# A change to a kernel

A Trainium2 kernel in raw Bass. Each change is traced through the code before it is run; then its result is given, and at the end why.

## The inputs

From the reference program:

~~~python
kernel_name = 'mk_flamingo_gated_d2_seqx_r4_42fb79'
~~~

The reference program's inputs, by name, type and shape:

~~~text
x: float32 [32, 128, 256]
ctx_1024: float32 [32, 128, 256]
fside_BxS2_0: float32 [32, 128]
g_xattn: float32 [2]
g_ffn: float32 [2]
L0_xattn_w_q: float32 [256, 256]
L0_xattn_b_q: float32 [256]
L0_xattn_w_k: float32 [256, 256]
L0_xattn_b_k: float32 [256]
L0_xattn_w_v: float32 [256, 256]
L0_xattn_b_v: float32 [256]
L0_xattn_w_o: float32 [256, 256]
L0_xattn_b_o: float32 [256]
L0_ffn_gamma: float32 [256]
L0_ffn_beta: float32 [256]
L0_ffn_Wg: float32 [8, 256]
L0_ffn_bg: float32 [8]
L0_ffn_W1: float32 [8, 1024, 256]
L0_ffn_b1: float32 [8, 1024]
L0_ffn_W2: float32 [8, 256, 1024]
L0_ffn_b2: float32 [8, 256]
L1_xattn_Wq: float32 [256, 256]
L1_xattn_Wk: float32 [256, 256]
L1_xattn_Wv: float32 [256, 256]
L1_xattn_Wo: float32 [256, 256]
L1_ffn_slot_query: float32 [1, 16, 256]
L1_ffn_d_Wq: float32 [256, 256]
L1_ffn_d_Wk: float32 [256, 256]
L1_ffn_d_Wv: float32 [256, 256]
L1_ffn_d_Wo: float32 [256, 256]
L1_ffn_d_bq: float32 [256]
L1_ffn_d_bk: float32 [256]
L1_ffn_d_bv: float32 [256]
L1_ffn_d_bo: float32 [256]
L1_ffn_c_Wq: float32 [256, 256]
L1_ffn_c_Wk: float32 [256, 256]
L1_ffn_c_Wv: float32 [256, 256]
L1_ffn_c_Wo: float32 [256, 256]
L1_ffn_c_bq: float32 [256]
L1_ffn_c_bk: float32 [256]
L1_ffn_c_bv: float32 [256]
L1_ffn_c_bo: float32 [256]
L1_ffn_e_ln_g: float32 [16, 256]
L1_ffn_e_ln_b: float32 [16, 256]
L1_ffn_e_W1: float32 [16, 256, 1024]
L1_ffn_e_b1: float32 [16, 1024]
L1_ffn_e_Wg: float32 [16, 256, 1024]
L1_ffn_e_bg: float32 [16, 1024]
L1_ffn_e_W2: float32 [16, 1024, 256]
L1_ffn_e_b2: float32 [16, 256]
~~~

## The kernel

This version passes the check below. Parts that the changes do not touch are left out, as marked.

~~~python
import itertools
from contextlib import ExitStack
import numpy as np
import concourse.bass as bass
from concourse import mybir
ALU = mybir.AluOpType
ACT = mybir.ActivationFunctionType
AX = mybir.AxisListType.X
F32 = mybir.dt.float32
I32 = mybir.dt.int32
U32 = mybir.dt.uint32
F32R = mybir.dt.float32r
BF16 = mybir.dt.bfloat16
P = 128
B, D, H = 32, 256, 16
DH = D // H
C = D // P
HC = H // C
G = 4
E0, F0 = 8, 1024
E1, F1, NS = 16, 1024, 16
# ... lines 22 to 30 left out
SPARE = SINGLES + 2
DUMP = E0 * ROWS_EACH
ARENA = 33776
EPS = 1e-5
QSCALE = 0.25
# ... lines 36 to 43 stand in the diff
    def at(self, item, step):
        if isinstance(item, int):
            item = min(item, self.items - 1)
        return item * len(self.steps) + (self.steps.index(step) + 1 + self.base)
def build(nc, a, out):
    ctx = ExitStack()
    with ctx:
# ... lines 51 to 54 left out
        def track(name, steps, items=B, base=0):
            return Track(sem(name), steps.split(), items, base)
        x_all = sb("x_all", [P, B + 1, D])
        w_at = nc.sbuf_base
        w_sb = sb("w_sb", [P, len(WEIGHTS), C, D])
        row_sb = sb("row_sb", [P, len(ROWS), D])
        col_sb = sb("col_sb", [P, len(COLS), C])
# ... lines 62 to 93 left out
        cv = {}
        at = 0
# ... lines 96 to 99 left out
        row = {n: row_sb[:, i] for i, n in enumerate(ROWS)}
        col = {n: col_sb[:, i] for i, n in enumerate(COLS)}
# ... lines 102 to 114 left out
        xT = carve(C, P)
# ... lines 116 to 132 left out
        xn = carve(3, D)
# ... lines 134 to 136 left out
        mv = carve(2, 2)
        rstd = carve(2, 2)
        rv = carve(2)
        rq = carve(2)
# ... lines 141 to 145 left out
        both = rounded("both_r", place[0], E0)
# ... lines 147 to 218 left out
        dVb = carve(2, D)
# ... lines 220 to 222 left out
        mk = carve(C, HC, NS)
# ... lines 224 to 289 left out
        ps = [psS[:, 0, :], psS[:, 1, :], psT[:, 0, :], psT[:, 1, :]]
# ... lines 291 to 298 left out
        scat = [sem("scat0"), sem("scat1")]
        def before(eng, s, value):
            if not isinstance(value, int) or value > 0:
                eng.wait_ge(s, value)
        def dma_at(i, u, n=1):
            return (i - u) * (8 * n) + 16 * n
# ... lines 305 to 312 left out
        def valid(i):
            return not isinstance(i, int) or 0 <= i < B
# ... lines 315 to 351 left out
            nc.vector.tensor_tensor(bvm[:, :, :], col["cbv"][:, :, None].to_broadcast([P, C, 2]),
                                    cv["parity"][:, None, :].to_broadcast([P, C, 2]), ALU.mult)
            nc.vector.tensor_scalar(nbeta[:, :], col["beta"], -1.0, None, ALU.mult)
# ... lines 355 to 357 left out
                nc.vector.tensor_scalar(xn_columns[:, C + c, :], ones[:, :], col["beta"][:, c:c + 1], None, ALU.mult)
                last = nc.vector.tensor_scalar(xn_columns[:, c, :], ones[:, :], col["bv0"][:, c:c + 1], None, ALU.mult)
# ... lines 360 to 364 left out
        def folded_rows(dve):
            dve.wait_ge(setup_p, 1)
            nc.vector.tensor_tensor(row["bo0"], ps[7][:, 0:D], row["bo0"], ALU.add).then_inc(setup_v, 1)
            nc.vector.tensor_tensor(bg_sb[:, :], ps[7][:, D:D + E0], bg_sb[:, :], ALU.add).then_inc(setup_v, 1)
            for c in range(C):
                nc.vector.tensor_scalar(wg_sb[:, c, :], wg_sb[:, c, :], col["gamma"][:, c:c + 1], None, ALU.mult)
            dve.wait_ge(setup_a, 1)
            nc.vector.tensor_scalar(row["cbo"], row["cbo"], tg[:, 3:4], None, ALU.mult)
            dve.wait_ge(setup_v, 5)
            nc.vector.tensor_scalar(row["bo0"], row["bo0"], tg[:, 0:1], None, ALU.mult).then_inc(setup_v, 1)
        def attention(L):
# ... lines 376 to 379 left out
            kv_p = track(n + "kv_p", "K V", B if A else B - STASH)
            pre_p = track(n + "pre_p", "xT Q")
# ... lines 382 to 384 left out
            av_p = track(n + "av_p", "av")
            o_p = track(n + "o_p", "avT aT O")
            kv_a = track(n + "kv_a", "K V")
            pre_a = track(n + "pre_a", "xT Q")
            ex_a = track(n + "ex_a", "a b")
            m_a = track(n + "m_a", "mT")
            av_a = track(n + "av_a", "av aT")
# ... lines 392 to 394 left out
            ln_g = track(n + "ln_g", "var rstd")
            if A:
# ... lines 397 to 402 left out
                n2_v = track(n + "n2_v", "stats mean rv xn grow shift res")
                n2_g = track(n + "n2_g", "rstd")
            else:
                ld_y = [sem(n + "ld_y0"), sem(n + "ld_y1")]
                mix_v = track(n + "mix_v", "y0 y1")
# ... lines 408 to 415 stand in the diff
                st_x = [sem(n + "st_x0"), sem(n + "st_x1")]
                end_g = track(n + "end_g", "x")
                x1_g = track(n + "x1_g", "hi lo")
                a1_last.update(ctx=ld_ctx, v=x2_v, o=out_v, m=m_a, s=s_p)
            steps = range(-2, B + 4 if A else B + 5)
# ... lines 421 to 435 left out
            def sync(sp):
                for k in steps:
                    if A and k == B - 1:
                        sp.wait_ge(kv_p.sem, kv_p.at(B - 1, "V"))
# ... lines 440 to 457 left out
                    if not A and valid(k - 4):
                        sp.wait_ge(end_g.sem, end_g.at(k - 4, "x"))
                        sp.dma_start(x_dram[k - 4], x_all[:, k - 3]).then_inc(st_x[k % 2], 16)
                    if A and valid(k + 4) and k + 4 >= 2:
                        before(sp, ln_v.sem, ln_v.at(k + 2, "stats"))
                        sp.dma_start(x_all[:, k + 5], a["x"][k + 4]).then_inc(ld_x[k % 2], 16)
                    if valid(k + 3) and k + 3 >= (2 if A else early + STASH):
                        i = k + 3
                        if A or i >= early + STASH + 2:
                            sp.wait_ge(kv_p.sem, kv_p.at(kv(k + 1), "V"))
                        else:
                            sp.wait_ge(kv_p.sem, kv_p.at(early - 1, "V"))
                        sp.dma_start(ctxT[:, i % 2].rearrange("p c t -> p (c t)"), a["ctxT"][i]).then_inc(ld_ctx[i % 2], 16)
                    if A and valid(k):
                        before(sp, zeroed[k % 2], dma_at(k - 2, k % 2) if k >= 2 else 0)
                        sp.dma_start(xs_dram[0:DUMP, :].rearrange("(e r) d -> r e d", e=E0)[k * P:(k + 1) * P],
                                     zero[:, None, :].to_broadcast([P, E0, D])).then_inc(zeroed[k % 2], 16)
# ... lines 475 to 477 left out
            def tensor(pe):
# ... lines 479 to 571 left out
                for k in steps:
# ... lines 573 to 578 left out
                    if valid(k - 2):
                        pe.wait_ge(av_a.sem, av_a.at(k - 2, "av"))
# ... lines 581 to 591 left out
                    if A and valid(k - 4):
                        pe.wait_ge(rk_v.sem, rk_v.at(k - 4, "both"))
                        before(pe, av_a.sem, av_a.at(k - 2, "av"))
# ... lines 595 to 597 left out
                    if not A and valid(k - 4):
                        pe.wait_ge(n4_v.sem, n4_v.at(k - 4, "xh"))
                        before(pe, av_a.sem, av_a.at(k - 2, "av"))
                        for c in range(C):
                            last = nc.tensor.transpose(ps[4][:, c * P:(c + 1) * P], xc[:, c * P:(c + 1) * P], cv["ident"])
                        last.then_inc(x1_p.sem, 1)
                    if valid(k + 1):
                        pe.wait_ge(ln_v.sem, ln_v.at(k + 1, "xh"))
                        before(pe, pre_a.sem, pre_a.at(k, "xT"))
# ... lines 607 to 613 stand in the diff
                                                       cv["ident"])
                        last.then_inc(pre_p.sem, 1)
                    if not A and valid(k - 2):
                        pe.wait_ge(out_v.sem, out_v.at(k - 2, "att"))
                        for c in range(C):
                            last = nc.tensor.transpose(ps[7][:, c * P:(c + 1) * P],
                                                       att[:, c * HC:(c + 1) * HC, :].rearrange("p h d -> p (h d)"), cv["ident"])
# ... lines 621 to 623 left out
                    if A and valid(k - 3):
                        pe.wait_ge(n2_v.sem, n2_v.at(k - 3, "xn"))
                        before(pe, av_a.sem, av_a.at(k - 2, "av"))
                        before(pe, rk_v.sem, rk_v.at(k - 4, "run") if valid(k - 4) else 0)
                        for c in range(C):
                            last = nc.tensor.transpose(ps[4][:, c * P:(c + 1) * P], xn[:, (k - 3) % 3, c * P:(c + 1) * P],
# ... lines 630 to 632 left out
                    if A and valid(k - 2):
                        pe.wait_ge(out_v.sem, out_v.at(k - 2, "att"))
                        for c in range(C):
                            last = nc.tensor.transpose(ps[7][:, c * P:(c + 1) * P],
                                                       att[:, c * HC:(c + 1) * HC, :].rearrange("p h d -> p (h d)"), cv["ident"])
                        last.then_inc(o_p.sem, 1)
                    if not A and valid(k - 4):
                        pe.wait_ge(x1_a.sem, x1_a.at(k - 4, "xT"))
                        for m in range(C):
                            for c in range(C):
                                last = nc.tensor.matmul(ps[4][:, m * P:(m + 1) * P], qa[:, c, m * P:(m + 1) * P],
                                                        x_all[:, k - 4, c * P:(c + 1) * P], start=c == 0, stop=c == C - 1)
                        last.then_inc(x1_p.sem, 1)
                    if not A and valid(k - 5):
                        pe.wait_ge(x2_v.sem, x2_v.at(k - 5, "pn"))
                        before(pe, pre_a.sem, pre_a.at(k + 1, "xT"))
                        for c in range(C):
                            last = nc.tensor.transpose(ps[5][:, c * P:(c + 1) * P], pn[:, c, :], cv["ident"])
                        last.then_inc(x2_p.sem, 1)
                    if valid(k + 1):
                        pe.wait_ge(pre_a.sem, pre_a.at(k + 1, "xT"))
                        if A and k == -1:
                            pe.wait_ge(ld_q, 16)
                        for m in range(C):
                            for c in range(C):
                                last = nc.tensor.matmul(ps[6][:, m * P:(m + 1) * P], wq[:, c, m * P:(m + 1) * P],
                                                        xT[:, c, :], start=c == 0, stop=c == C - 1)
# ... lines 660 to 679 left out
                    if not A and valid(k - 4):
                        before(pe, kv_a.sem, kv_a.at(k + 1, "V"))
                        before(pe, x2_a.sem, x2_a.at(k - 5, "pT"))
                        if k == 4:
                            pe.wait_ge(lo_g.sem, lo_g.at(0, "dv"))
                        pe.wait_ge(x1_g.sem, x1_g.at(k - 4, "lo"))
# ... lines 686 to 692 stand in the diff
                        last.then_inc(x2_p.sem, 1)
                    if valid(k):
                        pe.wait_ge(mx_v.sem, mx_v.at(k, "lo"))
                        before(pe, pre_a.sem, pre_a.at(k + 1, "Q"))
                        nc.tensor.matmul(ps[6][:, 0:P], m2[:, :, :, :].rearrange("p g e j -> p (g e j)"), ident_b[:, :],
                                         start=True, stop=True).then_inc(m_p.sem, 1)
                    if valid(k - 1):
                        pe.wait_ge(ex_a.sem, ex_a.at(k - 1, "b"))
                        pe.wait_ge(kv_a.sem, kv_a.at(k - 1, "V"))
                        before(pe, av_a.sem, av_a.at(k - 2, "av"))
# ... lines 703 to 705 left out
                        else:
                            before(pe, x1_v.sem, x1_v.at(k - 4, "s1"))
# ... lines 708 to 715 left out
                    if A and k == B + 2:
                        pe.wait_ge(ld_prep, 48)
                        for m in range(C):
                            for c in range(C):
                                last = nc.tensor.matmul(ps[7][:, m * NS:(m + 1) * NS], prep_w[:, 0, c, m * P:(m + 1) * P],
# ... lines 721 to 724 left out
                    if A and k == B + 3:
# ... lines 726 to 732 left out
                        for m in range(C):
                            last = nc.tensor.matmul(ps[7][:, m:m + 1], qbd[:, m, :, :].rearrange("p h s -> p (h s)"),
                                                    col["dbk"][:, m:m + 1], start=True, stop=True)
# ... lines 736 to 739 left out
            def scalar(act):
# ... lines 741 to 752 left out
                def values(i, bank):
                    nc.scalar.copy(vz[:, i % 3, :, 0, :], ps[bank][:, D:2 * D].rearrange("p (h d) -> p h d", h=H))\
# ... lines 755 to 761 left out
                def stashed_values(i):
                    nc.scalar.copy(vz[:, i % 3, :, 0, :], stash[i - early][:, D:2 * D].rearrange("p (h d) -> p h d", h=H))\
                        .then_inc(kv_a.sem, 1)
                def put_away(n):
                    act.wait_ge(stash_p, n + 1)
                    nc.scalar.copy(stash[n], ps[stash_bank[n]][:, :]).then_inc(stash_a, 1)
# ... lines 768 to 773 left out
                else:
                    nc.scalar.activation(table[:, :], ones[:, 0:1], ACT.Exp)
                    for i in range(early):
                        act.wait_ge(kv_p.sem, kv_p.at(i, "V"))
                        keys(i, early_bank[i])
                        values(i, early_bank[i])
                    for name in parts:
                        nc.scalar.copy(split[name][0][:, :, :], w[name]).then_inc(hi_a.sem, 1)
                for k in steps:
# ... lines 783 to 785 left out
                    if A and k == 1:
                        act.wait_ge(setup_p, 1)
                        act.wait_ge(ld_kv, 16)
                        for name in parts:
                            nc.scalar.copy(split[name][0][:, :, :], w[name]).then_inc(hi_a.sem, 1)
                    if A and 8 <= k < 24:
                        o = E0 + (k - 8) * 256
                        if k == 8:
                            act.wait_ge(ld_ring, 16)
                        nc.scalar.copy(wb_hi[:, 0, o:o + 256], wb_raw[:, 0, o:o + 256]).then_inc(first_hi, 1)
                    if valid(k - 2):
# ... lines 797 to 802 stand in the diff
                                             bias=0.0 if A else fsT[:, k - 1:k]).then_inc(ex_a.sem, 1)
                    if valid(k + 1) and stashed(k + 1):
                        before(act, st_p.sem, st_p.at(k - 2, "b"))
                        stashed_keys(k + 1)
                        before(act, av_p.sem, av_p.at(k - 2, "av"))
                        stashed_values(k + 1)
                    elif valid(k + 1) and k + 1 >= early:
                        act.wait_ge(kv_p.sem, kv_p.at(kv(k + 1), "V"))
                        before(act, st_p.sem, st_p.at(k - 2, "b"))
                        keys(k + 1, 6)
                        before(act, av_p.sem, av_p.at(k - 2, "av"))
                        values(k + 1, 6)
                    if not A and valid(k - 4):
                        act.wait_ge(x1_p.sem, x1_p.at(k - 4, "xT"))
                        before(act, x1_p.sem, x1_p.at(k - 5, "V"))
                        before(act, st_x[(k - 5) % 2], dma_at(k - 5, (k - 5) % 2) if k >= 5 else 0)
                        nc.scalar.copy(x_all[:, k - 4], ps[4][:, 0:D]).then_inc(x1_a.sem, 1)
                    if valid(k + 1):
                        act.wait_ge(pre_p.sem, pre_p.at(k + 1, "xT"))
                        before(act, pre_p.sem, pre_p.at(k, "Q"))
                        nc.scalar.copy(xT.rearrange("p c t -> p (c t)"), ps[5][:, 0:D]).then_inc(pre_a.sem, 1)
                    if A and k == -1:
                        act.wait_ge(kv_p.sem, kv_p.at(0, "V"))
                        values(0, 7)
                    if not A and valid(k - 2):
# ... lines 828 to 831 left out
                        nc.scalar.copy(aT if A else aT_hi[:, :, :], ps[7][:, 0:D].rearrange("p (c t) -> p c t", c=C))\
                            .then_inc(av_a.sem, 1)
                    if A and valid(k - 3):
                        act.wait_ge(rt_p.sem, rt_p.at(k - 3, "xnT"))
                        nc.scalar.copy(xnT.rearrange("p c t -> p (c t)"), ps[4][:, 0:D]).then_inc(rt_a.sem, 1)
# ... lines 837 to 840 left out
                    if A and valid(k - 2):
# ... lines 842 to 845 left out
                        nc.scalar.copy(aT if A else aT_hi[:, :, :], ps[7][:, 0:D].rearrange("p (c t) -> p c t", c=C))\
# ... lines 847 to 853 left out
                    if not A and valid(k - 5):
                        act.wait_ge(x2_p.sem, x2_p.at(k - 5, "pT"))
                        before(act, x2_p.sem, x2_p.at(k - 6, "av"))
                        nc.scalar.copy(pnT.rearrange("p c t -> p (c t)"), ps[5][:, 0:D]).then_inc(x2_a.sem, 1)
# ... lines 858 to 864 left out
                    if valid(k):
                        act.wait_ge(m_p.sem, m_p.at(k, "mT"))
                        nc.scalar.copy(mT[:, :], ps[6][:, 0:P]).then_inc(m_a.sem, 1)
                    if not A and valid(k - 4):
                        act.wait_ge(x1_v.sem, x1_v.at(k - 4, "neg"))
                        before(act, x2_v.sem, x2_v.at(k - 5, "pn"))
                        for c in range(C):
                            nc.scalar.activation(sc[:, c, :], sc[:, c, :], ACT.Exp, bias=snx[:, c:c + 1],
                                                 accum_out=sz[:, c:c + 1]).then_inc(x1_a.sem, 1)
            def vector(dve):
                if not A:
                    nc.vector.memset(m2[:, :, :, :].rearrange("p g e j -> p (g e j)"), 0.0)
                for k in steps:
# ... lines 878 to 891 left out
                    cur, nxt, out_i, ln_i, rt_i, sl_i = k, k + 2, k - 2, k - 3, k - (3 if A else 4), k - (4 if A else 5)
                    if A and valid(ln_i):
                        dve.wait_ge(out_v.sem, out_v.at(ln_i, "x"))
                        nc.vector.bn_stats(stat[:, 1, :], x_all[:, ln_i + 1]).then_inc(n2_v.sem, 1)
# ... lines 896 to 903 left out
                    if A and valid(ln_i):
                        dve.wait_ge(n2_v.sem, n2_v.at(ln_i, "stats"))
                        nc.vector.bn_aggr(mv[:, 1, :], stat[:, 1, :]).then_inc(n2_v.sem, 1)
                        dve.wait_ge(n2_v.sem, n2_v.at(ln_i, "mean"))
                        before(dve, n2_g.sem, n2_g.at(ln_i - 1, "rstd"))
                        nc.vector.scalar_tensor_tensor(out=rv, in0=cv["lnmul"], scalar=mv[:, 1, 1:2], in1=cv["lnadd"],
                                                       op0=ALU.mult, op1=ALU.add).then_inc(n2_v.sem, 1)
                    if not A and valid(sl_i):
                        dve.wait_ge(x1_a.sem, x1_a.at(sl_i, "e1"))
                        nc.vector.reciprocal(srz, sz).then_inc(x2_v.sem, 1)
                        dve.wait_ge(x2_v.sem, x2_v.at(sl_i, "rz"))
                        before(dve, x2_p.sem, x2_p.at(sl_i - 1, "pT"))
                        nc.vector.tensor_tensor(pn, sc, srz[:, :, None].to_broadcast([P, C, P]), ALU.mult)\
                            .then_inc(x2_v.sem, 1)
# ... lines 918 to 922 left out
                    if valid(out_i):
# ... lines 924 to 928 left out
                        nc.vector.tensor_tensor(att, avT[:, :, 0, :], rden[:, :, None].to_broadcast([P, H, DH]),
                                                ALU.mult).then_inc(out_v.sem, 1)
                    if not A and valid(ln_i):
                        dve.wait_ge(out_v.sem, out_v.at(ln_i, "x"))
                        nc.vector.bn_stats(stat[:, 1, :], x_all[:, ln_i + 1]).then_inc(n4_v.sem, 1)
                    if not A and valid(nxt):
                        dve.wait_ge(ld_y[nxt % 2], dma_at(nxt, nxt % 2, 2))
                        nc.vector.scalar_tensor_tensor(out=x_all[:, nxt + 1], in0=yg[:, nxt % 2, 0, :],
                                                       scalar=wts[:, 0, nxt:nxt + 1], in1=x_all[:, nxt + 1],
                                                       op0=ALU.mult, op1=ALU.add).then_inc(mix_v.sem, 1)
                    if not A and valid(ln_i):
                        dve.wait_ge(n4_v.sem, n4_v.at(ln_i, "stats"))
                        nc.vector.bn_aggr(mv[:, 1, :], stat[:, 1, :]).then_inc(n4_v.sem, 1)
                    if not A and valid(nxt):
                        dve.wait_ge(mix_v.sem, mix_v.at(nxt, "y0"))
                        nc.vector.scalar_tensor_tensor(out=x_all[:, nxt + 1], in0=yg[:, nxt % 2, 1, :],
                                                       scalar=wts[:, 1, nxt:nxt + 1], in1=x_all[:, nxt + 1],
                                                       op0=ALU.mult, op1=ALU.add).then_inc(mix_v.sem, 1)
                    if valid(nxt):
                        if A:
                            dve.wait_ge(ld_x[nxt % 2], dma_at(nxt, nxt % 2))
                        else:
                            dve.wait_ge(mix_v.sem, mix_v.at(nxt, "y1"))
                        nc.vector.bn_stats(stat[:, 0, :], x_all[:, nxt + 1]).then_inc(ln_v.sem, 1)
# ... lines 953 to 968 stand in the diff
                            .then_inc(rk_v.sem, 1)
                    if A and valid(ln_i):
                        nc.vector.tensor_scalar(rs[:, 0:1], rq[:, 0:1], tg[:, 2:3], 1.0, ALU.mult, ALU.add)\
                            .then_inc(n2_v.sem, 1)
                        nc.vector.tensor_scalar(rs[:, 1:2], mv[:, 1, 0:1], tg[:, 2:3], rq[:, 0:1], ALU.mult, ALU.mult)\
                            .then_inc(n2_v.sem, 1)
# ... lines 975 to 979 left out
                    if not A and valid(out_i):
                        dve.wait_ge(av_a.sem, av_a.at(out_i, "aT"))
                        before(dve, o_p.sem, o_p.at(out_i - 1, "O"))
                        nc.vector.tensor_tensor(aT_lo[:, :, :], ps[7][:, 0:D].rearrange("p (c t) -> p c t", c=C),
                                                aT_hi[:, :, :], ALU.subtract).then_inc(aT_v.sem, 1)
                    if valid(cur):
# ... lines 986 to 992 left out
                        nc.vector.tensor_tensor(mrest, mx, m2[:, :, 0, :], ALU.subtract).then_inc(mx_v.sem, 1)
# ... lines 994 to 996 left out
                        nc.vector.tensor_tensor(m2[:, :, 2, :], mrest, m2[:, :, 1, :], ALU.subtract).then_inc(mx_v.sem, 1)
                    if not A and valid(rt_i):
                        dve.wait_ge(x1_p.sem, x1_p.at(rt_i, "s"))
                        before(dve, x2_v.sem, x2_v.at(sl_i, "pn"))
                        for c in range(C):
                            nc.vector.tensor_scalar(sc[:, c, :], ps[4][:, c * P:(c + 1) * P], qac[:, c:c + 1], None,
                                                    ALU.add, ALU.max, accum_out=smx[:, c:c + 1]).then_inc(x1_v.sem, 1)
                        dve.wait_ge(x1_v.sem, x1_v.at(rt_i, "s1"))
                        nc.vector.tensor_scalar(snx, smx, -1.0, None, ALU.mult).then_inc(x1_v.sem, 1)
                    if valid(nxt):
                        dve.wait_ge(ln_g.sem, ln_g.at(nxt, "rstd"))
                        before(dve, pre_p.sem, pre_p.at(k, "xT"))
                        nc.vector.tensor_scalar(xh[:, nxt % 2, :], x_all[:, nxt + 1], mv[:, 0, 0:1], rstd[:, 0, 1:2],
                                                ALU.subtract, ALU.mult).then_inc(ln_v.sem, 1)
                    if A and valid(rt_i):
                        dve.wait_ge(rt_p.sem, rt_p.at(rt_i, "lg"))
                        nc.vector.tensor_tensor(lg, ps[5][:, D:D + E0], bg_sb[:, :], ALU.add).then_inc(rt_v.sem, 1)
                        dve.wait_ge(rt_v.sem, rt_v.at(rt_i, "lg"))
                        nc.vector.max(top_val[:, rt_i, :], lg).then_inc(rt_v.sem, 1)
                        dve.wait_ge(rt_v.sem, rt_v.at(rt_i, "top"))
                        nc.vector.max_index(idx8[:, :], top_val[:, rt_i, :], lg).then_inc(rt_v.sem, 1)
                        dve.wait_ge(rt_v.sem, rt_v.at(rt_i, "idx"))
                        nc.vector.tensor_copy(top_idx[:, rt_i, :], idx8[:, 0:2]).then_inc(rt_v.sem, 1)
                    if not A and valid(ln_i):
                        dve.wait_ge(n4_g.sem, n4_g.at(ln_i, "rstd"))
                        before(dve, x1_p.sem, x1_p.at(ln_i - 1, "xT"))
                        nc.vector.tensor_scalar(xc, x_all[:, ln_i + 1], mv[:, 1, 0:1], rstd[:, 1, 1:2],
                                                ALU.subtract, ALU.mult).then_inc(n4_v.sem, 1)
                    if valid(out_i):
# ... lines 1026 to 1028 left out
                        nc.vector.scalar_tensor_tensor(out=x_all[:, out_i + 1], in0=ps[7][:, D:2 * D],
                                                       scalar=tg[:, L:L + 1], in1=x_all[:, out_i + 1],
                                                       op0=ALU.mult, op1=ALU.add).then_inc(out_v.sem, 1)
                    if A and valid(ln_i):
                        dve.wait_ge(n2_v.sem, n2_v.at(ln_i, "shift"))
                        nc.vector.tensor_scalar(x_all[:, ln_i + 1], x_all[:, ln_i + 1], rs[:, 0:1], rs[:, 1:2],
                                                ALU.mult, ALU.subtract).then_inc(n2_v.sem, 1)
# ... lines 1036 to 1049 stand in the diff
                                                ALU.add).then_inc(x2_v.sem, 1)
                    if A and k == 1:
                        folded_rows(dve)
                    if A and k == B + 3:
                        dve.wait_ge(prep_p, 1)
                        for m in range(C):
                            nc.vector.tensor_scalar(sqT[:, m, :], ps[7][:, m * NS:(m + 1) * NS], QSCALE, qcol[:, 1, m:m + 1],
                                                    ALU.mult, ALU.add).then_inc(prep_v, 1)
                        dve.wait_ge(prep_v, 2)
                        nc.vector.tensor_tensor(qbd, sqT[:, :, None, :].to_broadcast([P, C, HC, NS]),
                                                cv["mask8"][:, None, :, None].to_broadcast([P, C, HC, NS]), ALU.mult)\
                            .then_inc(prep_v, 1)
            def gpsimd(pool):
                def rsqrt(t, j, i, vname, rname):
                    nc.gpsimd.tensor_tensor(rstd[:, j, 0:1], mv[:, j, 1:2], eps_sb[:, :], ALU.add).then_inc(t.sem, 1)
                    pool.wait_ge(t.sem, t.at(i, vname))
                    nc.gpsimd.tensor_tensor(rstd[:, j, 1:2], rstd[:, j, 0:1], mhalf[:, :], ALU.pow).then_inc(t.sem, 1)
# ... lines 1067 to 1078 left out
                for k in steps:
                    if not A and valid(k + 3) and k >= -1:
                        gather(k + 3)
                    if A and valid(k - 3):
                        pool.wait_ge(n2_v.sem, n2_v.at(k - 3, "rv"))
                        before(pool, n2_v.sem, n2_v.at(k - 4, "shift"))
                        nc.gpsimd.tensor_tensor(rq, rv, mhalf[:, :].to_broadcast([P, 2]), ALU.pow).then_inc(n2_g.sem, 1)
                    if not A and valid(k - 3):
                        pool.wait_ge(n4_v.sem, n4_v.at(k - 3, "mean"))
                        before(pool, n4_v.sem, n4_v.at(k - 4, "xh"))
                        rsqrt(n4_g, 1, k - 3, "var", "rstd")
                    if valid(k + 2):
                        pool.wait_ge(ln_v.sem, ln_v.at(k + 2, "mean"))
                        before(pool, ln_v.sem, ln_v.at(k + 1, "xh"))
                        rsqrt(ln_g, 0, k + 2, "var", "rstd")
                    if A and valid(k - 1):
# ... lines 1095 to 1097 left out
                        nc.gpsimd.tensor_tensor(x_all[:, k], x_all[:, k], row["bo0"], ALU.add).then_inc(bias_g.sem, 1)
# ... lines 1099 to 1103 left out
                    if not A and valid(k - 4):
                        pool.wait_ge(x1_a.sem, x1_a.at(k - 4, "xT"))
                        before(pool, x1_p.sem, x1_p.at(k - 5, "V"))
# ... lines 1107 to 1109 left out
                        nc.gpsimd.tensor_tensor(x1_lo[:, :, :], v, x1_hi[:, :, :], ALU.subtract).then_inc(x1_g.sem, 1)
                    if valid(k + 2) and k + 2 >= ctx_first:
                        i = k + 2
                        pool.wait_ge(ld_ctx[i % 2], dma_at(i, i % 2) if A else 16 * ((i - early - STASH) // 2 + 2))
                        if i > ctx_first:
                            pool.wait_ge(kv_p.sem, kv_p.at(kv(i - 1), "V"))
# ... lines 1116 to 1119 left out
                    if not A and valid(k - 4):
                        pool.wait_ge(n4_v.sem, n4_v.at(k - 4, "xh"))
                        nc.gpsimd.tensor_tensor(x_all[:, k - 3], x_all[:, k - 3], row["cbo"], ALU.add).then_inc(end_g.sem, 1)
# ... lines 1123 to 1129 left out
                    if A and valid(k - 4):
# ... lines 1131 to 1134 left out
                        for c in range(2):
                            nc.gpsimd.indirect_dma_start(
                                out=xs_dram[:, :],
                                out_offset=bass.IndirectOffsetOnAxis(ap=slot_i[:, c, k - 4:k - 3].bitcast(U32), axis=0),
                                in_=xn[:, (k - 4) % 3, :], in_offset=None).then_inc(scat[k % 2], 16)
# ... lines 1140 to 1149 left out
        def routing():
            def vector(dve):
# ... lines 1152 to 1158 left out
                tt(cnt, next_row[:, :], cv["first"], ALU.subtract).then_inc(s, 1)
# ... lines 1160 to 1184 left out
                tt(ucmp, cv["iotau"][:, 0:PAIRS, None].to_broadcast([P, PAIRS, E0]), ue(pend[:, 1:]), ALU.is_ge).then_inc(s, 1)
                tt(pcnt[:, 0:E0], pend[:, 1:], pend[:, 0:E0], ALU.subtract).then_inc(s, 1)
# ... lines 1187 to 1198 left out
                tt(ex, top_val[:, :, :], top_val[:, :, 0, None].to_broadcast([P, B, E0]), ALU.subtract).then_inc(s, 1)
            def scalar(act):
                for n in range(2, STASH):
                    act.wait_ge(stash_p, n + 1)
                    nc.scalar.copy(stash[n], ps[stash_bank[n]][:, :]).then_inc(stash_a, 1)
# ... lines 1204 to 1207 left out
        def lone_units(dve):
# ... lines 1209 to 1219 left out
            tt(lcmp, iota[:, :, None].to_broadcast([P, SINGLES, E0]), ue(lcum), ALU.is_ge).then_inc(s, 1)
            tt(lstep, pcnt[:, 1:], pcnt[:, 0:E0], ALU.subtract).then_inc(s, 1)
# ... lines 1222 to 1255 left out
        def moe0():
# ... lines 1257 to 1343 left out
            def gpsimd(pool):
                for u in range(1, PAIRS):
                    for n, part in enumerate((slice(FC, FC + C * F0), slice(FC + C * F0, WROW))):
                        pool.wait_ge(w_a.sem, w_a.at(u - 1, f"w{n + 1}"))
                        nc.gpsimd.tensor_tensor(wb_lo[:, u % 2, part], wb_raw[:, u % 2, part], wb_hi[:, u % 2, part],
                                                ALU.subtract).then_inc(w_g.sem, 1)
# ... lines 1350 to 1483 left out
            def vector(dve):
# ... lines 1485 to 1499 left out
                for u in range(UNITS):
                    e = expert(u) if u else 0
                    if pair(u):
                        for b in range(4):
# ... lines 1504 to 1507 left out
                            nc.vector.tensor_tensor(hT_lo[:, 2 * b:2 * b + 2, :], v,
                                                    hT_hi[:, 2 * b:2 * b + 2, :], ALU.subtract).then_inc(h_v.sem, 1)
# ... lines 1510 to 1519 left out
                    nc.vector.tensor_tensor(yb[:, u % 2, 0:n, :], ps[5][:, 0:n * D].rearrange("p (t d) -> p t d", t=n),
                                            b2_sb[:, bass.ds(e, 1), :].to_broadcast([P, n, D]), ALU.add).then_inc(y_v.sem, 1)
            return sync, tensor, scalar, vector, gpsimd
        def moe1():
# ... lines 1524 to 1674 left out
            def scalar(act):
                def normalised(t):
                    act.wait_ge(pj.sem, pj.at(t, "hT"))
                    nc.scalar.copy(hT[:, :, t, :], ps[3][:, 0:D].rearrange("p (c r) -> p c r", c=C)).then_inc(aj.sem, 1)
# ... lines 1679 to 1695 left out
                for t in range(T):
# ... lines 1697 to 1713 left out
                    nc.scalar.copy(ugT[:, 0:4, :].rearrange("p f r -> p (f r)"), ps[2][:, :]).then_inc(ac2.sem, 1)
# ... lines 1715 to 1721 left out
            def vector(dve):
                def slots_out(t):
                    dve.wait_ge(pj.sem, pj.at(t, "o"))
                    nc.vector.tensor_tensor(orow[:, t, :], ps[0][:, 0:D], row["dbo"], ALU.add).then_inc(va.sem, 1)
# ... lines 1726 to 1729 left out
                def hat(t):
                    dve.wait_ge(gj.sem, gj.at(t, "rstd"))
# ... lines 1732 to 1766 left out
        def combine():
# ... lines 1768 to 1795 left out
            def tensor(pe):
# ... lines 1797 to 1808 left out
                def values(q):
                    before(pe, v_a.sem, v_a.at(q - 1, "v3"))
                    for m in range(C):
                        for j in range(4):
                            for r in range(4):
                                c, rows = (r + j) % 4, slice(32 * r, 32 * r + 32)
# ... lines 1815 to 1845 left out
            def scalar(act):
                def values(q, half):
                    act.wait_ge(v_p.sem, v_p.at(q, "v"))
                    before(act, o_p.sem, o_p.at(2 * q - 3, "o"))
                    for j in (2 * half, 2 * half + 1):
                        nc.scalar.copy(cvo[:, q % 2, j].rearrange("p c d -> p (c d)"), ps[3 + j][:, :]).then_inc(v_a.sem, 1)
                for i in range(N + 1):
                    if ok(i - 1):
                        act.wait_ge(t_p.sem, t_p.at(i - 1, "pT"))
                        before(act, o_p.sem, o_p.at(i - 3, "o"))
                        nc.scalar.copy(cpT[:, (i - 1) % 2].rearrange("p c t -> p (c t)"), ps[2][:, :]).then_inc(t_a.sem, 1)
# ... lines 1857 to 1867 left out
            def vector(dve):
                dve.wait_ge(m1_last["kv"].sem, m1_last["kv"].at(B // 8 - 1, "k"))
                pair_keys(nc.vector, 0).then_inc(k_v, 1)
                for i in range(N + 2):
                    if ok(i):
# ... lines 1873 to 1877 left out
                        nc.vector.tensor_tensor(heads(csc[:, i % 2]), heads(s),
                                                cmx.rearrange("p b h -> p (b h)")[:, :, None].to_broadcast([P, 2 * H, NS]),
                                                ALU.subtract).then_inc(s_v.sem, 1)
# ... lines 1881 to 1912 left out
        def setup():
            def sync(sp):
                ctx_in = a0_last["ctx"]
                squares = a["weights"]
                sp.dma_start(x_all[:, 1], a["x"][0]).then_inc(ld_x[0], 16)
# ... lines 1918 to 1922 left out
                sp.dma_start(x_all[:, 2], a["x"][1]).then_inc(ld_x[1], 16)
# ... lines 1924 to 1933 left out
                sp.dma_start(xs_dram[DUMP:, :].rearrange("(n p) d -> p n d", p=P),
                             zero[:, None, :].to_broadcast([P, SPARE, D])).then_inc(zero_dump, 16)
            def vector(dve):
# ... lines 1937 to 1943 left out
                nc.vector.tensor_scalar(qcol[:, 0, :], col["bq0"], QSCALE, None, ALU.mult)
                nc.vector.tensor_copy(ident_b[:, :], cv["ident"])
                nc.vector.tensor_tensor(bkm[:, :, :], col["bk0"][:, :, None].to_broadcast([P, C, 2]),
                                        cv["parity"][:, None, :].to_broadcast([P, C, 2]), ALU.mult).then_inc(setup_v, 1)
# ... lines 1948 to 1968 left out
def arrange(i):
    f = {k: np.ascontiguousarray(v) for k, v in i.items()}
    def chunks(m):
        return m.reshape(-1, P, m.shape[-1]).transpose(1, 0, 2).reshape(P, -1)
    p = "L1_ffn_"
    by_tile = [8 * c + 2 * r + h for r in range(4) for c in range(C) for h in range(2)]
    heads = (DH * np.array(by_tile)[:, None] + np.arange(DH)).reshape(-1)
# ... lines 1976 to 1984 stand in the diff
                            np.broadcast_to(np.arange(UNITS + 1), (P, UNITS + 1)),
                            np.broadcast_to(ROWS_EACH * np.arange(E0), (P, E0)),
                            np.full((P, E0), ROWS_EACH),
                            (t[:, None] // DH) % 2 == np.arange(2),                             (t[:, None] % 32 < 12) & (t[:, None] % 4 == np.arange(4)),
                            np.where(t[:, None] % 32 % 3 > np.arange(2), -1, 0), t[:, None] % 32 // 3 == np.arange(8),
                            t[:, None] // DH == np.arange(2 * HC) % HC,
# ... lines 1991 to 2016 left out
    s = {
        "dq": chunks(f[p + "d_Wq"]), "dkT": chunks(f[p + "d_Wk"].T),
        "slotT": f[p + "slot_query"][0].T.reshape(C, P, NS).transpose(1, 0, 2).reshape(P, -1),
# ... lines 2020 to 2023 left out
        "rows": np.stack(rows).reshape(1, -1), "cols": np.stack(cols).reshape(-1, P).T,
# ... lines 2025 to 2039 left out
~~~

## The check

Each version is built for the chip and then run in the instruction-level simulator with its race detector on. The run must end, and the outputs must be finite and agree with the reference within bounds. A version can fail by a data race, a semaphore race, a deadlock, NaN or inf, wrong values, a read of memory that it has not written, or a refusal by the build. The simulator fills memory that was never written with NaN and refuses most reads of bytes that still belong to an earlier tile.

## Change 1, to the kernel above

~~~diff
--- before.py
+++ after.py
@@ -36,8 +36,8 @@
 CONSTS = {"ident": 128, "tri": 128, "mask8": 8, "iota8": 8, "thr": 32, "iotau": UNITS + 1, "first": 8, "dsh": 8,
           "parity": 2, "pick": 4, "part": 2, "mine": 8, "mask16": 16, "lnmul": 2, "lnadd": 2}
 WEIGHTS = ["q0", "k0", "v0", "o0", "q1", "k1", "v1", "o1", "dv", "do", "cq", "ck", "cv", "co"]
-ROWS = ["bo0", "dbv", "dbo", "cbo"]
-COLS = ["bq0", "bk0", "bv0", "dbq", "dbk", "cbq", "cbk", "cbv", "gamma", "beta"]
+ROWS = ["bo0", "dbo", "cbo"]
+COLS = ["bq0", "bk0", "bv0", "dbq", "dbk", "cbq", "cbk", "cbv", "gamma", "beta", "dbv"]
 class Track:
     def __init__(self, sem, steps, items, base=0):
         self.sem, self.steps, self.items, self.base = sem, steps, items, base
@@ -408,8 +408,8 @@
                 n4_v = track(n + "n4_v", "stats mean xh")
                 n4_g = track(n + "n4_g", "var rstd")
                 x1_p = track(n + "x1_p", "xT s V")
-                x1_a = track(n + "x1_a", "xT e0 e1")
-                x1_v = track(n + "x1_v", "s0 s1 neg V")
+                x1_a = track(n + "x1_a", "xT e0 e1 V")
+                x1_v = track(n + "x1_v", "s0 s1 neg")
                 x2_p = track(n + "x2_p", "pT av")
                 x2_a = track(n + "x2_a", "pT")
                 x2_v = track(n + "x2_v", "rz pn mask sum")
@@ -607,7 +607,7 @@
                         if A:
                             before(pe, rt_v.sem, rt_v.at(k - 4, "lg") if valid(k - 4) else 0)
                         else:
-                            before(pe, x1_v.sem, x1_v.at(k - 5, "V"))
+                            before(pe, x1_a.sem, x1_a.at(k - 5, "V"))
                             before(pe, x2_v.sem, x2_v.at(k - 6, "mask"))
                         for c in range(C):
                             last = nc.tensor.transpose(ps[5][:, c * P:(c + 1) * P], xh[:, (k + 1) % 2, c * P:(c + 1) * P],
@@ -686,7 +686,7 @@
                         thrice(ps[5][:, D:2 * D], (x1_hi, x1_lo), split["dv"]).then_inc(x1_p.sem, 1)
                     if not A and valid(k - 5):
                         pe.wait_ge(x2_a.sem, x2_a.at(k - 5, "pT"))
-                        pe.wait_ge(x1_v.sem, x1_v.at(k - 5, "V"))
+                        pe.wait_ge(x1_a.sem, x1_a.at(k - 5, "V"))
                         for m in range(C):
                             last = nc.tensor.matmul(ps[5][:, m * P:(m + 1) * P], dVb[:, (k - 5) % 2, m * P:(m + 1) * P],
                                                     pnT[:, m, :], start=True, stop=True)
@@ -797,6 +797,10 @@
                         act.wait_ge(av_p.sem, av_p.at(k - 2, "av"))
                         before(act, o_p.sem, o_p.at(k - 3, "avT"))
                         nc.scalar.copy(avS.rearrange("p g t -> p (g t)"), ps[4][:, :]).then_inc(av_a.sem, 1)
+                    if not A and valid(k - 5):
+                        act.wait_ge(x1_p.sem, x1_p.at(k - 5, "V"))
+                        before(act, x2_v.sem, x2_v.at(k - 6, "mask"))
+                        nc.scalar.copy(dVb[:, (k - 5) % 2, :], ps[5][:, D:2 * D]).then_inc(x1_a.sem, 1)
                     if valid(k - 1):
                         act.wait_ge(st_p.sem, st_p.at(k - 1, "a"))
                         nc.scalar.activation(pT[:, 2:4, :], psT[:, :, :], ACT.Exp,
@@ -953,16 +957,16 @@
                     if valid(nxt):
                         dve.wait_ge(ln_v.sem, ln_v.at(nxt, "stats"))
                         nc.vector.bn_aggr(mv[:, 0, :], stat[:, 0, :]).then_inc(ln_v.sem, 1)
+                    if A and valid(ln_i):
+                        dve.wait_ge(n2_g.sem, n2_g.at(ln_i, "rstd"))
+                        before(dve, scat[(ln_i - 3) % 2], dma_at(ln_i - 3, (ln_i - 3) % 2, 2) if valid(ln_i - 3) else 0)
+                        nc.vector.tensor_scalar(xn[:, ln_i % 3, :], x_all[:, ln_i + 1], mv[:, 1, 0:1], rq[:, 1:2],
+                                                ALU.subtract, ALU.mult).then_inc(n2_v.sem, 1)
                     if A and valid(sl_i):
                         dve.wait_ge(rk_p.sem, rk_p.at(sl_i, "rank"))
                         nc.vector.tensor_tensor(pos2, ps[4][:, 0:E0], next_row[:, :], ALU.add).then_inc(rk_v.sem, 1)
                         nc.vector.tensor_tensor(next_row[:, :], ps[4][:, E0:2 * E0], next_row[:, :], ALU.add)\
                             .then_inc(rk_v.sem, 1)
-                    if A and valid(ln_i):
-                        dve.wait_ge(n2_g.sem, n2_g.at(ln_i, "rstd"))
-                        before(dve, scat[(ln_i - 3) % 2], dma_at(ln_i - 3, (ln_i - 3) % 2, 2) if valid(ln_i - 3) else 0)
-                        nc.vector.tensor_scalar(xn[:, ln_i % 3, :], x_all[:, ln_i + 1], mv[:, 1, 0:1], rq[:, 1:2],
-                                                ALU.subtract, ALU.mult).then_inc(n2_v.sem, 1)
                     if A and valid(sl_i):
                         dve.wait_ge(rk_v.sem, rk_v.at(sl_i, "run"))
                         nc.vector.tensor_tensor(ohp2, oh2, pos2[:, None, :].to_broadcast([P, 2, E0]), ALU.mult)\
@@ -1036,14 +1040,12 @@
                     if not A and valid(sl_i):
                         dve.wait_ge(x2_p.sem, x2_p.at(sl_i, "av"))
                         before(dve, x2_v.sem, x2_v.at(sl_i - 1, "sum"))
-                        nc.vector.tensor_tensor(mk, ps[5][:, 0:D].rearrange("p (c h s) -> p c h s", c=C, h=HC),
-                                                cv["mask8"][:, None, :, None].to_broadcast([P, C, HC, NS]),
-                                                ALU.mult).then_inc(x2_v.sem, 1)
-                    if not A and valid(rt_i):
-                        dve.wait_ge(x1_p.sem, x1_p.at(rt_i, "V"))
-                        before(dve, x2_p.sem, x2_p.at(rt_i - 1, "av"))
-                        nc.vector.tensor_tensor(dVb[:, rt_i % 2, :], ps[5][:, D:2 * D], row["dbv"], ALU.add)\
-                            .then_inc(x1_v.sem, 1)
+                        for c in range(C):
+                            last = nc.vector.scalar_tensor_tensor(
+                                out=mk[:, c], in0=ps[5][:, c * P:(c + 1) * P].rearrange("p (h s) -> p h s", h=HC),
+                                scalar=col["dbv"][:, c:c + 1], in1=cv["mask8"][:, :, None].to_broadcast([P, HC, NS]),
+                                op0=ALU.add, op1=ALU.mult)
+                        last.then_inc(x2_v.sem, 1)
                     if not A and valid(sl_i):
                         dve.wait_ge(x2_v.sem, x2_v.at(sl_i, "mask"))
                         nc.vector.tensor_reduce(oT_all[:, :, :, sl_i], mk.rearrange("p c h s -> p c s h"), AX,
@@ -1976,9 +1978,9 @@
     squares = [f["L0_xattn_w_q"], f["L0_xattn_w_k"], f["L0_xattn_w_v"][:, heads], f["L0_xattn_w_o"][heads],
                f["L1_xattn_Wq"].T, f["L1_xattn_Wk"].T, f["L1_xattn_Wv"].T[:, heads], f["L1_xattn_Wo"].T[heads],
                f[p + "d_Wv"], f[p + "d_Wo"], f[p + "c_Wq"], f[p + "c_Wk"], f[p + "c_Wv"], f[p + "c_Wo"]]
-    rows = [f["L0_xattn_b_o"], f[p + "d_bv"], f[p + "d_bo"], f[p + "c_bo"]]
+    rows = [f["L0_xattn_b_o"], f[p + "d_bo"], f[p + "c_bo"]]
     cols = [f["L0_xattn_b_q"], f["L0_xattn_b_k"], f["L0_xattn_b_v"][heads], f[p + "d_bq"], f[p + "d_bk"], f[p + "c_bq"], f[p + "c_bk"], f[p + "c_bv"],
-            f["L0_ffn_gamma"], f["L0_ffn_beta"]]
+            f["L0_ffn_gamma"], f["L0_ffn_beta"], f[p + "d_bv"]]
     t = np.arange(P)
     const = np.concatenate([np.eye(P), t[:, None] < t[None, :], t[:, None] // DH == np.arange(HC),
                             np.broadcast_to(np.arange(E0), (P, E0)), np.broadcast_to(P * np.arange(B), (P, B)),
~~~

### Trace

1. Hunks in order.
   - ROWS/COLS: `dbv` moves from `row_sb` (3 rows left) to `col_sb` (11 columns).
   - Tracks: `x1_a` gains a fourth step `V`; `x1_v` drops to `s0 s1 neg`.
   - PE: the guard before the `xh` transposes into ps[5], and the wait before the `av` matmul, move to `x1_a` `V`.
   - ACT: new copy `ps[5][:, D:2*D]` -> `dVb[:, (k-5)%2]`, early in trip k.
   - DVE, phase A: the `xn` block moves ahead of `pos2`/`next_row`.
   - DVE, phase not A: the mask becomes two `scalar_tensor_tensor` with `dbv`; the old `dVb` add goes, with its two waits.
   - `arrange`: rows and cols follow.

2. Is the bias algebra kept? `av` computes out[d, hs] = sum over tokens of dVb[t, d] * pnT[t, hs]. `pn` is `sc` times the reciprocal of `sz`, the accumulated sum of the exponentials, so its weights sum to 1. A bias on every row of dVb therefore adds dbv[d] to the result. In chunk c the partition is d, and `col["dbv"][:, c:c + 1]` is that column. The add precedes the mask multiply. The values agree up to rounding.

3. Names and layout: `f[p + "d_bv"]` is appended last in `cols`, matching the last COLS name; `dbo` and `cbo` keep their order in both lists. `col_sb` grows by 8 bytes and `row_sb` shrinks by 1024. Overlays on `w_at` are left out. Inside the printed code, the only users of `row["dbv"]` are removed.

4. Operand legality: ACT reads PSUM and writes SBUF, which it may do. The new DVE instruction has one PSUM tensor input (ps[5]), a [P,1] SBUF scalar, and an SBUF mask broadcast to [P, 8, 16]. in0 as `p (h s)` is [P, 8, 16] and `mk[:, c]` is the same. One PSUM tensor input is within the limit that the Trainium skill gives for VectorE.

5. Semaphore counts of `x1_a`, 4 per item. ACT in trip k issues V(k-5), then xT(k-4), then e0, e1(k-4). Trip 4: xT(0)=1, e0=2, e1=3. Trip 5: V(0)=4, xT(1)=5. Trip 36: V(31)=128. The order matches the track. `x1_v` has s0, s1, neg, so item 0 ends at 3 and `s1` of item i is 3i+2, and the printed waits go through `at`.

6. Does the early ACT wait deadlock? In trip k it needs x1_p V(k-5), issued by PE in trip k-1, and mask(k-6), from DVE in trip k-1. That mask needs av(k-6) from PE trip k-1, which needs V(k-6) from ACT trip k-1. Every edge goes back one trip. For k=5 the mask value is -4+3 = -1, so `before` emits nothing. No cycle in the printed lines.

7. `dVb` slot reuse: V(k-5) overwrites the slot that av(k-7) read. mask(k-6) follows av(k-6), and PE completes matmuls in order, so av(k-7) is done. The reader av(k-5) waits for `x1_a.at(k - 5, "V")`. Closed.

8. `mk`: only the second write increments, and `tensor_reduce` waits for `mask`. Both writes are on DVE, and the Trainium skill calls its queue strict FIFO. `sum` of item k-6 still guards the overwrite. Also closed.

9. Phase A move: `n2_v` still counts stats, mean, rv, xn. The `xn` wait on `n2_g` rstd needs rv(k-3), issued earlier by DVE in the same trip, and shift(k-4) from the previous trip. `scat` of item k-6 was issued by Pool in trip k-2. DVE already waited for `rt_p` lg(k-6) in trip k-3, so the PE read of the old xn slot is past. `next_row` is still fenced by `run` before `ohp2`.

10. Bank ps[5], steady state. When ACT reads columns D:2D in trip k, which PE writes to that bank can be in flight? av(k-6) is before mask(k-6), which ACT waits for. The next PE write is the `xh` transpose in trip k, which waits for V(k-5). At k=10: V(5)=24 is required before `xh` of item 11. Ordered, and DVE's mask(k-6) read is ordered too.

11. Tail, k from 31 on: `valid(k + 1)` is false, so that guard vanishes. The next PE write into ps[5] before V(k-4) is the transpose of `pn`, columns 0:D. Does an earlier wait cover it? At k=31 PE first meets `pe.wait_ge(x1_a.sem, x1_a.at(k - 4, "xT"))`, value 4*27+1 = 109, above V(26)=108. ACT increments in order, so the copy is done. This holds while k-4 <= 31, that is up to k=35.

12. Last trip, k=36 (`range(-2, B + 5)`): k-4=32 is invalid, so that wait is absent as well. PE's printed block for item 31 waits for `x2_v.at(31, "pn")` and `pre_a.at(37, "xT")`, clamped to item 31. `pn(31)` on DVE waits for `x1_a` e1(31)=127 and `x2_p` pT(30). V(31) is 128, so neither implies it. ACT's V(31) waits for x1_p V(31) and mask(30), and nothing makes PE wait for that copy before `transpose(ps[5][:, c * P:(c + 1) * P], pn[:, c, :], ...)`. The first wait naming V(31) is the one before `av`, after the transposes.

13. Did the removed DVE block provide this order? Yes: the old V(31) read was on DVE in trip 35, ahead of pn(31), so the `pn` wait covered it. Now an ACT read of ps[5] D:2D and a PE write of ps[5] 0:D, same bank and all quadrants, are unordered. The Trainium skill says a TensorE write and a ScalarE read on one bank and quadrant collide even at disjoint columns. In time, ACT starts at mask(30), while DVE must still run the sum, reciprocal and pn first, so actual overlap is unlikely, though no semaphore excludes it. Lines 573 to 578 at the head of the PE trip are left out and could matter if they hold a wait that covers V.

14. Weighing: values, counts and deadlock close. The one open place is the last trip's `pn` transpose against the ACT copy of V(31), a bank conflict on ps[5] that no printed wait orders. A detector working by order should report it; one needing overlap in time would probably let it go. The forecast is a data race, with real doubt.

Verdict before the run: it fails with a data race (chance of passing: 42 in 100).

### Result

The version failed with a data race.

~~~text
PsumBankConflict: PSUM bank conflict (core 0): PE WRITE(ps5) and the earlier Activation READ(ps5) both use PSUM bank 5, partitions 0-31, and nothing orders them: the earlier instruction is Activation instruction #1572 and engine PE is only synchronized with Activation instructions through #1571.
Prior Instruction I-19069 : ACT TensorCopy wait:S[a1_x2_v]>=123 out=[dt.float32@arena_set+30912:[[33776, 128], [1, 256]]] in=[dt.float32@ps5_set+256:[[512, 128], [1, 256]]]  update:S[a1_x1_a]++1
Current Instruction I-14753 :  PE Matmult wait:S[a1_pre_a]>=63 out=[dt.float32@ps5_set:[[512, 128], [1, 128]]] in=[dt.float32@const_set:[[396, 128], [1, 128]], dt.float32@arena_set+31424:[[33776, 128], [1, 128]]] start_tensor_calc=True stop_tensor_calc=True is_transpose=True tile_size=(128, 128) tile_position=(0, 0) 
~~~

## Trying a fix

Step 12 found it. Activation #1572 waits `a1_x2_v` >=123, mask(30), reads `ps5_set+256` and raises `a1_x1_a` to 128, V(31). The PE transpose, waiting `a1_pre_a` >=63, writes `ps5_set` columns 0:P. The repair must make that transpose await V(k-5).

~~~diff
--- before.py
+++ after.py
@@ -646,4 +646,5 @@
                     if not A and valid(k - 5):
                         pe.wait_ge(x2_v.sem, x2_v.at(k - 5, "pn"))
+                        pe.wait_ge(x1_a.sem, x1_a.at(k - 5, "V"))
                         before(pe, pre_a.sem, pre_a.at(k + 1, "xT"))
                         for c in range(C):
~~~

The wait orders the `pn` transposes after the ACT copy, in trip 36 as well, where its value is 128. That copy needs only V(k-5) from PE trip k-1 and mask(k-6) from DVE trip k-1, so no cycle arises, and no count changes. In earlier trips the order already held. The remaining risk is a fault after this point in the run, such as a later phase that relied on the removed DVE read; the printed waits show none. Chance of passing: 90 in 100.

The patched version passed the check.

The run confirms the order that the added wait supplies; the patched version was not run on a chip. It cures the fault and keeps the whole change, giving up only the freedom of the last trip's transposes to precede the copy. The later wait before `av` is now redundant. The sentence that the copy "needs only" V(k-5) and mask(k-6) is false: ACT's in-order queue also puts it behind its `av_p.at(k - 2, "av")` wait while item k-2 is valid.

## Why change 1 failed

The deciding rule, from the message and the Trainium skill's PSUM page, is that accesses by two engines to one bank and quadrant need an order between them, even at disjoint columns. Before the change, DVE itself read this half of the bank ahead of `pn`, so PE's `pn` wait covered that read.

On a chip the accesses would collide if they overlapped in time. ACT's copy can start once e1(31) and mask(30) are done, while DVE must still do the reciprocal and `pn`, so overlap looks unlikely; not run.

The trace in hindsight. The forecast was right, by the right cause. Step 12 decided it, and its values 127 and 128 recount correctly, as do 109 and 108 in step 11 and 24 in step 10.

One incomplete remark, in step 13: "ACT starts at mask(30)". The copy also stands behind e1(31) on ACT's in-order queue, so it starts after the later of the two, and the reciprocal waits for that same e1(31). The overlap margin may thus be narrower than stated, though the missing order is unaffected. Step 6's "Every edge goes back one trip" is not literally true: mask(k-6), av(k-6) and ACT's V(k-6) all lie in trip k-1, and only the chain as a whole goes back from ACT's trip k to its trip k-1. The finding of no cycle stands, and the patched version ran to its end.

Step 13's doubt about the left-out head of the PE trip is settled: PE was synchronized only through `#1571`. Step 14's doubt about the detector is settled too: the message reports missing order, not overlap.

To carry over. When a PSUM read moves from one engine to another, list every wait that had covered it on the old engine, then check the last pipeline trips, where `valid(...)` drops the waits that cover the new one.
